# A change to a kernel

A Trainium2 kernel in raw Bass. Each change is traced through the code before it is run; then its result is given, and at the end why.

## The inputs

From the reference program:

~~~python
kernel_name = 'mk_macaron_d1_jaxref_r4_16e6c2'
_drawn_inputs = setup_inputs
def setup_inputs(seed: int=0):
    np.random.seed(seed)
    _w = jnp.asarray
    def _L0_attn_setup():
        import jax, jax.numpy as jnp
        import numpy as np
        B, T, C = (4, 1024, 256)
        H = 16
        LS = 64
        EPS = 1e-06
        def rmsnorm(x, w):
            xf = x.astype(jnp.float32)
            y = xf * jax.lax.rsqrt(jnp.mean(xf * xf, axis=-1, keepdims=True) + EPS)
            return y.astype(x.dtype) * w
        key = jax.random.key(seed)
        k1, k2, k3 = jax.random.split(key, 3)
        x = jax.random.normal(k1, (B, T, C), dtype=jnp.float32)
        w_qkv = jax.random.normal(k2, (C, 3 * C), dtype=jnp.float32) * (1.0 / np.sqrt(C))
        ln_w = jnp.ones((C,), dtype=jnp.float32)
        w_proj = jax.random.normal(k3, (C, C), dtype=jnp.float32) * (1.0 / np.sqrt(C))
        return {'x': x, 'w_qkv': w_qkv, 'ln_w': ln_w, 'w_proj': w_proj}
    _L0_attn_in = _L0_attn_setup()
    def _L0_ffn_setup():
        import jax, jax.numpy as jnp
        import numpy as np
        B, S, H = (4, 512, 256)
        E, K = (8, 2)
        I_R, I_S = (4 * H, 8 * H)
        CAP_FACTOR = 1.25
        SCALE = 1.0
        key = jax.random.key(seed)
        ks = jax.random.split(key, 9)
        std = 0.02
        return {'x': jax.random.normal(ks[0], (B, S, H), jnp.float32), 'router_w': std * jax.random.normal(ks[1], (E, H), jnp.float32), 'rg': std * jax.random.normal(ks[2], (E, H, I_R), jnp.float32), 'ru': std * jax.random.normal(ks[3], (E, H, I_R), jnp.float32), 'rd': std * jax.random.normal(ks[4], (E, I_R, H), jnp.float32), 'sg': std * jax.random.normal(ks[5], (H, I_S), jnp.float32), 'su': std * jax.random.normal(ks[6], (H, I_S), jnp.float32), 'sd': std * jax.random.normal(ks[7], (I_S, H), jnp.float32)}
    _L0_ffn_in = _L0_ffn_setup()
    _d = {'L0_attn_x': _L0_attn_in['x'], 'L0_attn_w_qkv': _L0_attn_in['w_qkv'], 'L0_attn_ln_w': _L0_attn_in['ln_w'], 'L0_attn_w_proj': _L0_attn_in['w_proj'], 'L0_ffn_router_w': _L0_ffn_in['router_w'], 'L0_ffn_rg': _L0_ffn_in['rg'], 'L0_ffn_ru': _L0_ffn_in['ru'], 'L0_ffn_rd': _L0_ffn_in['rd'], 'L0_ffn_sg': _L0_ffn_in['sg'], 'L0_ffn_su': _L0_ffn_in['su'], 'L0_ffn_sd': _L0_ffn_in['sd']}
    _x0 = _d['L0_attn_x']
    _d['L0_attn_x'] = jax.random.normal(jax.random.fold_in(jax.random.key(seed), 1), (2, 2048, 256), dtype=_x0.dtype)
    del _x0
    return _d
def setup_inputs(seed=0):
    import zlib
    import numpy as np
    out = dict(_drawn_inputs(seed))
    spreads = {'L0_attn_ln_w': (1.0, 0.2)}
    factors = {'L0_ffn_router_w': 3.758, 'L0_ffn_rg': 3.293, 'L0_ffn_ru': 3.254, 'L0_ffn_rd': 3.248}
    for name, (base, spread) in spreads.items():
        noise = np.random.default_rng([zlib.crc32(name.encode()), seed]).standard_normal(out[name].shape)
        drawn = base * np.exp(spread * noise) if base else spread * noise
        out[name] = jnp.asarray(drawn.astype(out[name].dtype))
    for name, factor in factors.items():
        out[name] = (out[name] * factor).astype(out[name].dtype)
    return out
~~~

## The kernel

This version passes the check below. Parts that the changes do not touch are left out, as marked.

~~~python
import math
from contextlib import ExitStack
import concourse.bass as bass
from concourse import mybir
F32 = mybir.dt.float32
F32R = mybir.dt.float32r
I32 = mybir.dt.int32
ALU = mybir.AluOpType
ACT = mybir.ActivationFunctionType
AX = mybir.AxisListType.X
P = 128
LN_EPS = 1e-5
# ... lines 13 to 15 left out
GROUP = 64
HD = 16
def wait(eng, semaphore, value):
    if value > 0:
        eng.wait_ge(semaphore, value)
def program(nc, x_in, w_qkv, ln_w, w_proj, router_w, rg, ru, rd, sg, su, sd, out):
    B, S, C = x_in.shape
# ... lines 23 to 28 left out
    KC = C // P
# ... lines 30 to 38 left out
    NH = C // HD
# ... lines 40 to 46 left out
    PAIRS = C // HD // 2
    PARTS = 3
    HROWS = PARTS * HD
# ... lines 50 to 52 left out
    with ExitStack() as ctx:
        def dram(name, shape, dt):
            return nc.dram_tensor(name, shape, dt, kind="Internal").ap()
        def sb(name, shape, dt, on=ctx):
            return on.enter_context(nc.sbuf_tensor(name, shape, dt))
# ... lines 58 to 63 left out
        heads_d = dram("heads_d", [2, 2, PAIRS, PARTS, HD, C], F32)
# ... lines 65 to 73 left out
        ident = sb("ident", [P, P], F32)
# ... lines 75 to 124 left out
        h_s = sb("h_s", [P, 2, SB], F32)
        hh = sb("hh", [P, 2, SB], F32R)
        hl = sb("hl", [P, 2, SB], F32R)
        zn = sb("zn", [P, 2, BT, ROW], F32)
        sb("pad_w0", [P, 40], F32)
        ffn_mem = ExitStack()
        w0 = sb("w0", [P, 2, NCH, PIECE], F32R, ffn_mem)
        xr = sb("xr", [P, 2, MAXT, ROW], F32, ffn_mem)
        eo = sb("eo", [P, 2, MAXT, C], F32, ffn_mem)
        ffn_mem.close()
        att = ExitStack()
        aw = sb("aw", [P, 2, KC, 4 * C], F32R, att)
        raw_att = ExitStack()
        aw_s = sb("aw_s", [P, KC, 4 * C], F32, raw_att)
        raw_att.close()
        k_t = sb("k_t", [2 * HROWS, NH // 2, 2, P], F32R, att)
        q_t = sb("q_t", [2 * HROWS, NH, 2, GROUP], F32R, att)
        qkh = sb("qkh", [P, 2, C], F32R, att)
        qkl = sb("qkl", [P, 2, C], F32R, att)
        lnw = sb("lnw", [P, C], F32, att)
        vv = sb("vv", [P, VDEEP, NH * 64 + 4], F32R, att)
        azn = sb("azn", [P, C], F32, att)
        azh = sb("azh", [P, KC, P], F32R, att)
        azl = sb("azl", [P, KC, P], F32R, att)
        qk = sb("qk", [P, 2, C], F32, att)
        p_s = sb("p_s", [P, NH, GROUP], F32, att)
        smax = sb("smax", [P, NH], F32, att)
# ... lines 152 to 158 stand in the diff
        yl = sb("yl", [P, KC, P], F32R, att)
        half_s = sb("half_s", [P, NH, GROUP // 2], F32, att)
        ssq = sb("ssq", [P, 2], F32, att)
        spare = sb("spare", [P, 1], F32, att)
        qke = sb("qke", [P, 2], F32, att)
        qkr = sb("qkr", [P, 2], F32, att)
        ast = sb("ast", [P, 6], F32, att)
        amv = sb("amv", [P, 2, 2], F32, att)
        ave = sb("ave", [P, 2], F32, att)
        ard = sb("ard", [P, 2], F32, att)
        att.close()
        gate_up_p = psum("gate_up_p", [P, 2, 512])
        out_p = psum("out_p", [P, 2, 512])
        quad = psum("quad", [P, 2, 512])
        misc = psum("misc", [P, 2, 512])
        gate_p = [gate_up_p[:, 0, :], quad[:, 0, :]]
        up_p = [gate_up_p[:, 1, :], quad[:, 1, :]]
        names = """const x_l0 x_l1 gate_full silu_done up_full h_done hh_done down_done hl_done hl_fused h_last hh_last hl_last down_last added_last
            warm x_first ln_first ln_late first_rows first_t first_zh
            eo_done shared_added misc_full misc_free st_in0 st_in1 first_in0 first_in1 first_in2 first_in3 wh_done wh_half wl_done
            ln_st ln_a ln_b ln_c ln_v ln_r ln_m ln_var ln_rstd ln_z zh_done zsv0 zsv1 zin0 zin1 r_in rt rt_in rt_mask rt_gap rt_exp
            rt_slot rt_rows scat0 scat1 xr_in0 xr_in1 meta_done
            sadd0 sadd1 y_sv0 y_sv1 xs_in0 xs_in1 o_sv0 o_sv1 init
            aw_in aw_h aw_l av a_zn a_rs a_qke a_qr a_sub a_t a_zh a_zl a_qk a_v a_sq a_qn a_s
            a_exp a_pt a_ph a_pl a_vh a_vl a_y a_yn a_rt a_rr a_yh a_yl a_o a_x a_pad a_const a_qkt a_qkh a_qkl
            qkh_sv0 qkh_sv1 qkl_sv0 qkl_sv1 heads_in0 heads_in1 a_masked a_max a_rden a_den a_half a_quarter pool_const""".split()
        sm = {n: sem(n) for n in names}
        W = [w0, w1]
        first_in = [sm["first_in0"], sm["first_in1"], sm["first_in2"], sm["first_in3"]]
        FIRST_COUNT = [48, 48, 80, 80]
        FIRST_GROUP = [0, 1, 2, 2, 3, 3, 3, 3]
        FIRST_AT = {0: 2, 1: 4, 2: 6}
        first_bank = lambda h: misc[:, h, :].rearrange("p (k c) -> p k c", k=KC)
        first_half = lambda h: slice(h * SB // 2, (h + 1) * SB // 2)
        x_l = [sm["x_l0"], sm["x_l1"]]
        zsv = [sm["zsv0"], sm["zsv1"]]
        zin = [sm["zin0"], sm["zin1"]]
        st_in = [sm["st_in0"], sm["st_in1"]]
        scat = [sm["scat0"], sm["scat1"]]
        xr_in = [sm["xr_in0"], sm["xr_in1"]]
        sadd = [sm["sadd0"], sm["sadd1"]]
        y_sv = [sm["y_sv0"], sm["y_sv1"]]
        xs_in = [sm["xs_in0"], sm["xs_in1"]]
        o_sv = [sm["o_sv0"], sm["o_sv1"]]
        qkh_sv = [sm["qkh_sv0"], sm["qkh_sv1"]]
        qkl_sv = [sm["qkl_sv0"], sm["qkl_sv1"]]
        heads_in = [sm["heads_in0"], sm["heads_in1"]]
        PH = {"s0": 0, "e": NB, "s1": NB + NEB}
        LEN = {"s0": NB, "e": NEB, "s1": NB}
        def blk(f, phase, b):
            return FB * f + PH[phase] + b
        def chunk(f, phase, b, c):
            return NCH * blk(f, phase, b) + c
        BEHIND = 2
        LAST = chunk(1, "s1", NB - 1, NCH - 1)
# ... lines 214 to 268 left out
        LAG = {"stats": 4, "z": 5, "keys": 6, "probs": 7, "out": 8}
# ... lines 270 to 292 left out
        def vv_at(rows, q, part):
            return vv[rows, q, 0:NH * 64].rearrange("p (j a c) -> p j a c", a=2, c=64)[:, :, part, :]
# ... lines 295 to 301 left out
        def _(pe):
            def split_product(dst, pairs, n):
                k = 0
                for ah, al, bh, bl in pairs:
                    for a, b in ((ah, bh), (ah, bl), (al, bh)):
                        last = pe.matmul(dst, a, b, start=(k == 0), stop=(k == 3 * n - 1))
                        k += 1
                return last
            def gate(n, z, c, buf, ncol):
                w = W[buf]
                wait(pe, sm["silu_done"], bank_before(n) + 1)
                split_product(gate_p[bank_of(n)][:, 0:ncol],
                              [(w[:, 0, c, k * P:(k + 1) * P], w[:, 1, c, k * P:(k + 1) * P],
                                zh[:, z, k, 0:ncol], zl[:, z, k, 0:ncol]) for k in range(KC)], KC).then_inc(sm["gate_full"], 1)
            def up(n, z, c, buf, ncol):
# ... lines 317 to 319 left out
                split_product(up_p[bank_of(n)][:, 0:ncol],
# ... lines 321 to 332 left out
            def down(n, c, buf, out, tiles):
# ... lines 334 to 336 left out
                for i, (a, hi) in enumerate(((hh, 0), (hl, 0), (hh, 1))):
                    for j in range(tiles):
                        o = (j % 2) * C
                        cols = slice(j * P, (j + 1) * P)
                        last = pe.matmul(out[:, j // 2, o:o + C], a[:, par, cols], w[:, hi, :],
# ... lines 342 to 344 left out
            def down_of(f, phase, b, c):
                buf = buf_of(f, unit_of(phase, b))
                if phase == "e":
                    down(chunk(f, phase, b, c), c, buf, out_p if b % 2 == 0 else misc[:, 1:2, :], ETILES[b % 2])
                else:
                    down(chunk(f, phase, b, c), c, buf, out_p, BT)
            def prep_transposes(f, b):
# ... lines 352 to 354 left out
                for k in range(KC):
                    for j in range(BT):
                        last = pe.transpose(misc[:, k, j * P:(j + 1) * P], zn[:, b % 2, j, k * P:(k + 1) * P], ident[:, :])
                last.then_inc(sm["misc_full"], 1)
            def row_transposes(f, b, k):
# ... lines 360 to 362 left out
                for j in range(ETILES[par]):
                    last = pe.transpose(misc[:, 0, j * P:(j + 1) * P], xr[:, par, j, k * P:(k + 1) * P], ident[:, :])
                last.then_inc(sm["misc_full"], 1)
            def router_product(f, b):
                pe.wait_ge(sm["misc_free"], use[(f, "R", "s0", b)])
                th, tl = zh[:, b % 2], zl[:, b % 2]
                for j in range(BT):
                    c = slice(j * P, (j + 1) * P)
                    for k in range(KC):
                        pe.matmul(misc[:, 0, 2 * E * j:2 * E * (j + 1)], th[:, k, c], router[:, k, :, :].rearrange("p a e -> p (a e)"),
                                  start=(k == 0), stop=False)
                        last = pe.matmul(misc[:, 0, 2 * E * j:2 * E * j + E], tl[:, k, c], router[:, k, 0, :],
                                         start=False, stop=(k == KC - 1))
                last.then_inc(sm["misc_full"], 1)
            def route_product(f, k):
# ... lines 378 to 381 left out
                at = misc[:, 0, 0:BT * E].rearrange("p (e t) -> p e t", t=BT)
# ... lines 383 to 413 left out
                    ncol = EBLOCK[b % 2] if phase == "e" else SB
                    ready(f, phase, b)
                    for c in range(NCH):
                        n, buf = chunk(f, phase, b, c), buf_of(f, unit_of(phase, b))
                        loaded(f, phase, b, c)
                        gate(n, b % 2, c, buf, ncol)
                        if phase == "s0" and (b, c) == LAST_ROWS:
                            row_transposes(f, 0, KC - 1)
                        up(n, b % 2, c, buf, ncol)
                        if n == 0:
                            pe.wait_ge(sm["rt_in"], 2)
                            router_product(0, 0)
                        if c == 1:
                            out_free(f, phase, b)
                        prev = chunk_before(f, phase, b, c)
                        if prev:
                            down_of(*prev)
                        if phase == "s0":
                            prep(f, b, c)
                        if phase == "e" and c in ROW_AT and b < NEB - 1:
                            row_transposes(f, b + 1, ROW_AT[c])
            def z_transpose(t, uses):
                pe.wait_ge(sm["a_zn"], t + 1)
                wait(pe, sm["a_rr"], t - 2)
                if uses:
                    pe.wait_ge(sm["misc_free"], max(uses) + 1)
                for k in range(KC):
                    last = pe.transpose(misc[:, 1, k * P:(k + 1) * P], azn[:, k * P:(k + 1) * P], ident[:, :])
                last.then_inc(sm["a_t"], 1)
            def inverse_transposes(t):
                pe.wait_ge(sm["a_rden"], t + 1)
# ... lines 445 to 465 stand in the diff
                    pe.wait_ge(sm["a_pl"], t - 1)
                else:
                    wait(pe, sm["a_qkl"], t)
                for j in range(2):
                    for k in range(KC):
                        o = j * C + k * P
                        last = pe.transpose(misc[:, 0, o:o + P], qk[:, j, k * P:(k + 1) * P], ident[:, :])
                last.then_inc(sm["a_qkt"], 1)
            def prob_transposes(t, z, uses):
                pe.wait_ge(sm["a_exp"], t + 1)
                pe.wait_ge(sm["a_qkl"], z if z is not None else NT)
                pe.wait_ge(sm["a_zl"], z + 1 if z is not None else NT)
                wait(pe, sm["a_rr"], t)
                if uses:
                    pe.wait_ge(sm["misc_free"], max(uses) + 1)
                for j in range(NH // 2):
                    last = pe.transpose(misc[:, j // 4, (j % 4) * P:(j % 4 + 1) * P],
                                        p_s[:, 2 * j:2 * j + 2, :].rearrange("p h d -> p (h d)"), ident[:, :])
                last.then_inc(sm["a_pt"], 1)
            def scores(t, z, out):
                pe.wait_ge(heads_in[t % 2], 48 * (t // 2 + 1))
                if z is not None:
                    pe.wait_ge(sm["a_vl"], z + 1)
                elif out is not None:
                    pe.wait_ge(sm["a_o"], out + 1)
                queries = q_t[:, :, :, :].rearrange("p i a c -> p (i a c)")
                for j in range(NH // 2):
                    o = (j % 4) * P
                    for g, rows in ((1, P), (0, GROUP + 2)):
                        own = slice(GROUP * g, GROUP * g + GROUP)
                        at = (4 * (2 * (j // 4) + g) + j % 4) * P - GROUP * g
                        last = pe.matmul(quad[0:rows, j // 4, o:o + P].rearrange("p (r c) -> p r c", r=2),
                                         queries[:, at:at + rows],
                                         k_t[:, j, :, own], start=(g == 1), stop=True, skip_group_check=(g == 0))
                last.then_inc(sm["a_s"], 1)
            def values(t, z, keys, out):
                if z is None:
                    pe.wait_ge(sm["a_pl"], t + 1)
                if keys is not None:
                    pe.wait_ge(sm["a_masked"], keys + 1)
                elif out is not None:
                    pe.wait_ge(sm["a_o"], out + 1)
                q = t % VDEEP
                for j in range(NH // 2):
                    o = (j % 4) * P
                    dst = quad[0:GROUP + 2, j // 4, o:o + P]
                    vh, vl = (vv[:, q, (2 * j + a) * 64:(2 * j + a) * 64 + GROUP + 2] for a in range(2))
                    pe.matmul(dst, vh, ph[:, j, :], start=True, stop=False)
                    pe.matmul(dst, vh, pl[:, j, :], start=False, stop=False)
                    last = pe.matmul(dst, vl, ph[:, j, :], start=False, stop=True)
                last.then_inc(sm["a_y"], 1)
            def uses_by(f, b, c):
                return [u for (uf, *key), u in use.items() if uf == f and key[0] in "TRM" and key[1] != "e"
                        and STEPS_OF[f][key[-1]][key[0]] < (b, c)]
            def fused_step(s):
                f, phase, b, c = fused_chunk(s)
                z, keys, probs, out, ahead = (tile_at(s, stage) for stage in ("z", "keys", "probs", "out", "stats"))
                buf = buf_of(f, unit_of(phase, b))
                n = chunk(f, phase, b, c)
                pf, pb = prep_block(f, phase, b)
                uses = uses_by(pf, pb, c)
                if c == 0:
                    ready(f, phase, b)
                early_down = z is None or out is None or c == 0
                loaded(f, phase, b, c)
                gate(n, b % 2, c, buf, SB)
                if probs is not None and keys is None:
# ... lines 533 to 546 stand in the diff
                loaded(f, phase, b, c + 1)
                gate(n + 1, b % 2, c + 1, buf, SB)
                if z is not None:
                    head_transposes(z)
                if keys is not None and probs is not None:
                    scores(keys, z, out)
# ... lines 553 to 558 stand in the diff
                    prep(pf, pb, c)
                if probs is not None:
                    values(probs, z, keys, out)
                if c == 0:
# ... lines 563 to 570 stand in the diff
                for s in range(FSTEPS):
                    if s == LAG["stats"]:
                        pe.wait_ge(sm["aw_l"], 1)
                        pe.wait_ge(sm["a_pad"], 2)
                        pe.wait_ge(sm["eo_done"], NEB)
                    fused_step(s)
                pe.wait_ge(sm["a_o"], NT)
            def idle_products(n):
                for _ in range(n):
                    pe.matmul(out_p[:, 1, :], ones[:, :], hh[:, 1, :], start=True, stop=True)
            def first_transposes():
                for j in range(BT):
                    pe.wait_ge(*((sm["first_rows"], j + 1) if j < BT - 1 else (sm["ln_z"], 1)))
                    for k in range(KC):
                        o = k * SB // 2 + j % 2 * P
                        last = pe.transpose(misc[:, j // 2, o:o + P], zn[:, 0, j, k * P:(k + 1) * P], ident[:, :])
                    if j == 1:
                        last.then_inc(sm["first_t"], 1)
                last.then_inc(sm["misc_full"], 1)
            pe.wait_ge(sm["warm"], 1)
            idle_products(8)
            for landed, n in (("x_first", 2), ("ln_st", 2), ("ln_c", 1), ("ln_v", 3)):
                pe.wait_ge(sm[landed], 16 if landed == "x_first" else 1)
                idle_products(n)
            pe.wait_ge(sm["pool_const"], POOL_CONSTS)
            first_transposes()
            idle_products(4)
            blocks(0, "s0", range(NB))
# ... lines 599 to 605 left out
            for j in range(BT):
                pe.wait_ge(sm["hl_last"], j // 2 + 1)
                cols, o = slice(j * P, (j + 1) * P), j % 2 * C
                for i, (a, hi) in enumerate(((hh, 0), (hl, 0), (hh, 1))):
                    last = pe.matmul(out_p[:, j // 2, o:o + C], a[:, par, cols], w[:, hi, :], start=False, stop=(i == 2 and j % 2 == 1))
# ... lines 611 to 613 left out
        def _(act):
            def prep_high(f, b):
# ... lines 616 to 618 left out
                nc.scalar.copy(zh[:, b % 2, :, :], misc[:, :, :]).then_inc(sm["zh_done"], 1)
            def row_high(f, b, k):
# ... lines 621 to 623 left out
                nc.scalar.copy(zh[:, b % 2, k, 0:ncol], misc[:, 0, 0:ncol]).then_inc(sm["zh_done"], 1)
            def first_high(j):
                act.wait_ge(first_in[FIRST_GROUP[j]], FIRST_COUNT[FIRST_GROUP[j]])
                nc.scalar.copy(w0[:, 0, j, :], raw[:, j, :]).then_inc(sm["wh_done"], 1)
            def piece_high(f, u, j):
# ... lines 629 to 634 left out
                else:
                    act.wait_ge(sm["a_o"], NT)
                nc.scalar.copy(W[buf_of(f, u)][:, 0, j, :], stage[:, j % 2, :]).then_inc(sm["wh_done"], 1)
            def half_high(f, b, c):
# ... lines 639 to 641 left out
                nc.scalar.copy(W[buf_of(f, u)][:, 0, j, o:o + HALF_PIECE], stage[:, j % 2, o:o + HALF_PIECE]).then_inc(
# ... lines 643 to 647 left out
            def h_high(n, ncol):
                if n == LAST:
                    act.wait_ge(sm["down_done"], n - 1)
                    for h in range(2):
                        act.wait_ge(sm["h_last"], h + 1)
                        nc.scalar.copy(hh[:, n % 2, last_half(h)], h_s[:, n % 2, last_half(h)]).then_inc(sm["hh_last"], 1)
# ... lines 654 to 656 left out
                nc.scalar.copy(hh[:, n % 2, 0:ncol], h_s[:, n % 2, 0:ncol]).then_inc(sm["hh_done"], 1)
# ... lines 658 to 686 left out
            pairs = misc[:, :, :].rearrange("p b (j c) -> p (b j) c", c=P)
            def heads_high(t):
                act.wait_ge(sm["a_qkt"], t + 1)
                if t:
                    act.wait_ge(qkh_sv[(t - 1) % 2], 64 * ((t - 1) // 2 + 1))
                nc.scalar.copy(qkh[:, :, :], misc[:, 0, :].rearrange("p (j c) -> p j c", j=2)).then_inc(sm["a_qkh"], 1)
            def values_high(t):
                act.wait_ge(sm["a_v"], t + 1)
                wait(act, sm["a_y"], t + 1 - VDEEP)
                for g in range(2):
                    for r in range(2):
                        src = quad[64 * g:64 * g + 64, 1, 0:C].rearrange("p (j r d) -> p j r d", r=2, d=HD)[:, :, r, :]
                        o = 32 * g + HD * r
                        last = nc.scalar.copy(vv_at(slice(64 * r, 64 * r + 64), t % VDEEP, 0)[:, :, o:o + HD], src)
                last.then_inc(sm["a_vh"], 1)
            def fused_step(s):
                f, phase, b, c = fused_chunk(s)
                z, keys, probs, out, ahead = (tile_at(s, stage) for stage in ("z", "keys", "probs", "out", "stats"))
                n = chunk(f, phase, b, c)
                pf, pb = prep_block(f, phase, b)
                if out is not None:
                    act.wait_ge(sm["a_yn"], out + 1)
                    wait(act, sm["a_x"], out)
                    nc.scalar.copy(yh[:, :, :], y_s[:, :, :]).then_inc(sm["a_yh"], 1)
                silu(n, SB)
                if probs is not None:
                    act.wait_ge(sm["a_pt"], probs + 1)
                    wait(act, sm["a_y"], probs)
                    nc.scalar.copy(ph[:, :, :], pairs).then_inc(sm["a_ph"], 1)
                if z is not None:
                    act.wait_ge(sm["a_qk"], z + 1)
                    wait(act, sm["a_qke"], z)
                    wait(act, sm["a_qkt"], z)
                    for j in range(2):
                        nc.scalar.activation(qk[:, j, :], quad[:, 0, j * C:(j + 1) * C], ACT.Square,
                                             accum_out=ssq[:, j:j + 1]).then_inc(sm["a_sq"], 1)
                    values_high(z)
                heads_first = z is not None and c == 0
                if not heads_first:
                    h_high(n, SB)
                silu(n + 1, SB)
                if z is not None:
                    heads_high(z)
                if heads_first:
                    h_high(n, SB)
                if probs is not None:
                    act.wait_ge(sm["a_rt"], probs + 1)
                    wait(act, sm["a_yn"], probs)
                    nc.scalar.copy(rdt[:, :, :], chunks(misc[:, 1, C:2 * C])).then_inc(sm["a_rr"], 1)
                prep(pf, pb, c)
                if 0 <= refill(s) < NCH:
                    piece_high(1, 0, refill(s))
                if keys is not None:
                    nc.scalar.activation(spare[:, :], mhalf[:, 0:1], ACT.Exp)
                h_high(n + 1, SB)
                if ahead is not None:
                    act.wait_ge(sm["a_t"], ahead + 1)
                    wait(act, sm["a_v"], ahead)
                    nc.scalar.copy(azh[:, :, :], chunks(misc[:, 1, 0:C])).then_inc(sm["a_zh"], 1)
                if keys is not None:
                    act.wait_ge(sm["a_sub"], keys + 1)
                    nc.scalar.activation(p_s[:, :, :], p_s[:, :, :], ACT.Exp, scale=float(HD) ** -0.5).then_inc(sm["a_exp"], 1)
                prep(pf, pb, c + 1)
                if 0 <= refill(s) < NCH:
                    piece_high(1, 0, refill(s) + 1)
            def fused():
                for s in range(FSTEPS):
                    if s == 2:
                        act.wait_ge(sm["aw_in"], 48)
                        nc.scalar.copy(aw[:, 0, :, :], aw_s[:, :, :]).then_inc(sm["aw_h"], 1)
                    if s == LAG["stats"]:
                        act.wait_ge(sm["a_pad"], 2)
                        act.wait_ge(sm["a_const"], 1)
# ... lines 760 to 762 left out
            nc.scalar.copy(router[:, :, 0, :], router_s[:, :, :]).then_inc(sm["rt_in"], 1)
            for h, done in ((0, "first_zh"), (1, "zh_done")):
                act.wait_ge(sm["misc_full" if h else "first_t"], 1)
                nc.scalar.copy(zh[:, 0, :, first_half(h)], first_bank(h)).then_inc(sm[done], 1)
# ... lines 767 to 774 left out
        def _(dve):
# ... lines 776 to 778 left out
            def ln_stats(f, b):
                if f == 0:
                    dve.wait_ge(x_l[b % 2], 16 * (b // 2 + 1))
                else:
                    dve.wait_ge(sm["a_o"], BT * (b + 1))
# ... lines 784 to 798 left out
            def ln_var1(f, b):
# ... lines 800 to 805 left out
                v.reciprocal(rec[:, :], both[:, 0, :]).then_inc(sm["ln_r"], 1)
# ... lines 807 to 818 left out
            def prep_low(f, b):
                dve.wait_ge(sm["zh_done"], (NB + KC * NEB) * f + b + 1)
                v.tensor_tensor(zl[:, b % 2, :, :], misc[:, :, :], zh[:, b % 2, :, :], ALU.subtract).then_inc(sm["misc_free"], 1)
            def row_low(f, b, k):
                dve.wait_ge(sm["zh_done"], (NB + KC * NEB) * f + NB + KC * b + k + 1)
                ncol = EBLOCK[b % 2]
                v.tensor_tensor(zl[:, b % 2, k, 0:ncol], misc[:, 0, 0:ncol], zh[:, b % 2, k, 0:ncol],
# ... lines 826 to 833 left out
            def logits(f, b):
                dve.wait_ge(sm["misc_full"], use[(f, "R", "s0", b)] + 1)
                both = misc[:, 0, 0:2 * BT * E].rearrange("p (t a e) -> p t e a", a=2, e=E)
# ... lines 837 to 844 left out
            def expert_row(f, b, j):
                par, q = b % 2, b % 4
                out = out_p if par == 0 else misc[:, 1:2, :]
# ... lines 848 to 880 left out
            def over_experts(t):
                return t[:, :].unsqueeze(2).broadcast_to([P, BT, E])
# ... lines 883 to 907 left out
            def route3(f, k):
                dve.wait_ge(sm["misc_full"], use[(f, "M", k)] + 1)
                at = misc[:, 0, 0:BT * E].rearrange("p (e t) -> p t e", t=BT)
# ... lines 911 to 920 left out
            def route4(f, k):
# ... lines 922 to 924 left out
                then(v.reciprocal(rr[:, par, 0, :], den[:, :]))
# ... lines 926 to 1015 left out
            pairs = misc[:, :, :].rearrange("p b (j c) -> p (b j) c", c=P)
# ... lines 1017 to 1029 left out
            def values_low(t, groups=(0, 1)):
                dve.wait_ge(sm["a_vh"], t + 1)
                q = t % VDEEP
                for g in groups:
                    for r in range(2):
                        src = quad[64 * g:64 * g + 64, 1, 0:C].rearrange("p (j r d) -> p j r d", r=2, d=HD)[:, :, r, :]
                        o = 32 * g + HD * r
                        rows = slice(64 * r, 64 * r + 64)
                        last = v.tensor_tensor(vv_at(rows, q, 1)[:, :, o:o + HD], src, vv_at(rows, q, 0)[:, :, o:o + HD], ALU.subtract)
                if groups[-1]:
                    last.then_inc(sm["a_vl"], 1)
            def qk_normal(t):
                dve.wait_ge(sm["a_qr"], t + 1)
                wait(dve, sm["a_qkt"], t)
                for j in range(2):
                    last = v.scalar_tensor_tensor(out=qk[:, j, :], in0=quad[:, 0, j * C:(j + 1) * C], scalar=qkr[:, j:j + 1],
                                                  in1=lnw[:, :], op0=ALU.mult, op1=ALU.mult)
                last.then_inc(sm["a_qn"], 1)
            def heads_low(t):
                dve.wait_ge(sm["a_qkh"], t + 1)
                if t:
                    dve.wait_ge(qkl_sv[(t - 1) % 2], 32 * ((t - 1) // 2 + 1))
                v.tensor_tensor(qkl[:, :, :], misc[:, 0, :].rearrange("p (j c) -> p j c", j=2), qkh[:, :, :],
                                ALU.subtract).then_inc(sm["a_qkl"], 1)
            def masked(t):
                dve.wait_ge(sm["a_s"], t + 1)
                wait(dve, sm["a_pt"], t)
                wait(dve, sm["a_half"], t)
                v.tensor_tensor(p_s[:, :, :], quad[:, :, :].rearrange("p b (h c) -> p (b h) c", c=GROUP),
                                causal[:, :].unsqueeze(1).broadcast_to([P, NH, GROUP]), ALU.add).then_inc(sm["a_masked"], 1)
            def highest(t):
                dve.wait_ge(sm["a_masked"], t + 1)
                wait(dve, sm["a_sub"], t)
                v.tensor_reduce(smax[:, :], p_s[:, :, :], AX, ALU.max).then_inc(sm["a_max"], 1)
            def outputs(t):
                dve.wait_ge(sm["a_y"], t + 1)
                dve.wait_ge(sm["a_rr"], t + 1)
                wait(dve, sm["a_yl"], t)
                for g in range(2):
                    tokens = slice(GROUP * g, GROUP * g + GROUP)
                    for m in range(4):
                        rows = slice(32 * m, 32 * m + 32)
                        own = quad[32 * g:32 * g + 32, :, m * P + GROUP * g:m * P + GROUP * g + GROUP]
                        last = v.tensor_tensor(y_s[rows, :, tokens], own, rdt[rows, :, tokens], ALU.mult)
                last.then_inc(sm["a_yn"], 1)
            def prob_low(t):
                dve.wait_ge(sm["a_ph"], t + 1)
                v.tensor_tensor(pl[:, :, :], pairs, ph[:, :, :], ALU.subtract).then_inc(sm["a_pl"], 1)
            def row_sums(t):
                dve.wait_ge(sm["a_quarter"], t + 1)
                wait(dve, sm["a_rden"], t)
                v.tensor_reduce(den_a[:, :], half_s[:, :, 0:GROUP // 4], AX, ALU.add).then_inc(sm["a_den"], 1)
# ... lines 1082 to 1088 stand in the diff
            def others(s, second):
                if s >= 0:
                    f, phase, b, c = fused_chunk(s)
                    prep_others(*prep_block(f, phase, b), c + second)
            def fused_step(s):
                f, phase, b, c = fused_chunk(s)
                z, keys, probs, out, ahead = (tile_at(s, stage) for stage in ("z", "keys", "probs", "out", "stats"))
                n = chunk(f, phase, b, c)
                if ahead is not None and c:
                    stats(ahead)
                if s == 0:
                    half_low(0, NEB - 1, NCH - 1)
                prev = before(phase, b) if phase == "s1" or b else ("s1", NB - 1)
                if s == 0:
                    others(s - 1, 0)
                    for j in range(ETILES[1]):
                        expert_row(0, NEB - 1, j)
                elif c == 0:
                    add_shared(0 if prev[0] == "s1" else 1, *prev)
                if out is not None:
                    dve.wait_ge(sm["a_x"], out + 1)
                    v.tensor_tensor(xtile(out), quad[:, 1, C:2 * C], xtile(out), ALU.add).then_inc(sm["a_o"], 1)
                drained = z is None and out is not None
                if drained:
                    h_product(n, SB)
                    if probs is not None:
                        prob_low(probs)
                    fused_low(n)
# ... lines 1117 to 1124 stand in the diff
                if ahead is not None and not c:
                    stats(ahead)
                if probs is not None and not drained:
                    prob_low(probs)
                if z is not None:
                    dve.wait_ge(sm["a_sq"], 2 * z + 2)
                    wait(dve, sm["a_qr"], z)
                    v.tensor_scalar(qke[:, :], ssq[:, :], 1.0 / C, RMS_EPS, ALU.mult, ALU.add).then_inc(sm["a_qke"], 1)
                if probs is not None and not drained:
                    row_sums(probs)
                    inverse_sums(probs)
                heads_first = z is not None and c == 0
                if not heads_first and not drained:
                    h_product(n, SB)
                if z is not None and not heads_first:
                    qk_normal(z)
                    values_low(z)
                elif z is not None:
                    values_low(z, (0,))
                    qk_normal(z)
                    values_low(z, (1,))
                    h_product(n, SB)
                if ahead is not None:
                    normal(ahead)
                if not heads_first and not drained:
                    fused_low(n)
                if z is not None:
# ... lines 1152 to 1158 stand in the diff
                if keys is not None:
                    highest(keys)
                if keys is None or probs is not None:
                    h_product(n + 1, SB)
                banks(s)
                if probs is not None:
                    outputs(probs)
                if ahead is not None:
                    dve.wait_ge(sm["a_zh"], ahead + 1)
                    v.tensor_tensor(azl[:, :, :], chunks(misc[:, 1, 0:C]), azh[:, :, :], ALU.subtract).then_inc(sm["a_zl"], 1)
                fused_low(n + 1)
            def fused():
                for s in range(FSTEPS):
                    if s == 2:
                        dve.wait_ge(sm["aw_h"], 1)
                        v.tensor_tensor(aw[:, 1, :, :], aw_s[:, :, :], aw[:, 0, :, :], ALU.subtract).then_inc(sm["aw_l"], 1)
                    if s == LAG["stats"]:
                        dve.wait_ge(sm["a_const"], 1)
                    fused_step(s)
                others(FSTEPS - 1, 0)
                others(FSTEPS - 1, 1)
            def first_ln():
                for h, landed in ((0, sm["x_first"]), (1, x_l[0])):
                    dve.wait_ge(landed, 16)
                    for j in (2 * h, 2 * h + 1):
                        last = v.bn_stats(st[:, j, :], xtile(j))
                last.then_inc(sm["ln_st"], 1)
# ... lines 1186 to 1198 left out
                v.reciprocal(rec[:, :], vare[:, 0, 0, :]).then_inc(sm["ln_r"], 1)
# ... lines 1200 to 1220 left out
            for h, done in ((0, "first_zh"), (1, "zh_done")):
                dve.wait_ge(sm[done], 1)
# ... lines 1223 to 1241 left out
        def _(pool):
# ... lines 1243 to 1248 left out
            g.memset(ident[:, :], 0.0)
# ... lines 1250 to 1252 left out
            g.affine_select(out=ident[:, :], in_=ident[:, :], compare_op=ALU.not_equal, fill=1.0, base=0,
# ... lines 1254 to 1263 left out
            for dst, src, args in ((tok[:, :], itok[:, 0:NT], dict(pattern=[[P, NT]], base=0, channel_multiplier=1)),
# ... lines 1265 to 1267 left out
                then(g.tensor_copy(dst, src))
            assert k[0] == POOL_CONSTS, k[0]
            def attention_pads():
                pool.wait_ge(sm["aw_l"], 1)
                g.memset(q_t[:, :, 1, :].bitcast(F32), 0.0).then_inc(sm["a_pad"], 1)
                pool.wait_ge(sm["a_pad"], 1)
                g.memset(k_t[:, :, :, :].bitcast(F32), 0.0).then_inc(sm["a_pad"], 1)
                pool.wait_ge(sm["a_pad"], 2)
            def attention_consts():
                for par in range(2):
                    pool.wait_ge(sadd[par], SADD[par] * XB)
                g.memset(vv[:, :, :].bitcast(F32), 0.0).then_inc(sm["a_const"], 1)
                pool.wait_ge(sm["a_const"], 1)
# ... lines 1281 to 1288 left out
            def row_halves(t):
                pool.wait_ge(sm["a_exp"], t + 1)
# ... lines 1291 to 1295 left out
            def fused_step(s):
                f, phase, b, c = fused_chunk(s)
                z, keys, probs, out, ahead = (tile_at(s, stage) for stage in ("z", "keys", "probs", "out", "stats"))
                n = chunk(f, phase, b, c)
                if out is not None:
                    pool.wait_ge(sm["a_yh"], out + 1)
                    g.tensor_tensor(yl[:, :, :], y_s[:, :, :], yh[:, :, :], ALU.subtract).then_inc(sm["a_yl"], 1)
                if probs is not None:
                    row_halves(probs)
# ... lines 1305 to 1312 left out
                if 0 <= refill(s) < NCH:
                    pool.wait_ge(sm["a_qkl"], z + 1)
                    piece_low(refill(s))
                if keys is not None:
                    pool.wait_ge(sm["a_max"], keys + 1)
                    g.tensor_tensor(p_s[:, :, :], p_s[:, :, :],
                                    smax[:, :].unsqueeze(2).broadcast_to([P, NH, GROUP]), ALU.subtract).then_inc(sm["a_sub"], 1)
# ... lines 1320 to 1392 left out
        def _(sp):
# ... lines 1394 to 1440 left out
            def init_slots(f, i):
                sp.dma_start(slots_d[f].rearrange("(t p) c -> p t c", p=P)[:, i * INIT_TILES:(i + 1) * INIT_TILES, :],
                             empty[:, :].unsqueeze(1).broadcast_to([P, INIT_TILES, ROW])).then_inc(sm["init"], 16)
            def save_heads(t, src, done, landed, parts):
                par = t % 2
                sp.wait_ge(done, t + 1)
# ... lines 1447 to 1451 left out
            def load_heads(t):
# ... lines 1453 to 1455 left out
                sp.wait_ge(sm["a_pad"], 2)
# ... lines 1457 to 1464 left out
            def fused():
# ... lines 1466 to 1469 left out
                sp.dma_start(lnw[:, :], ln_w.rearrange("(a c) -> a c", a=1).broadcast_to([P, C])).then_inc(sm["aw_in"], 16)
# ... lines 1471 to 1474 left out
                for s in range(FSTEPS):
# ... lines 1476 to 1499 left out
                    if z is not None:
                        save_heads(z, qkh, sm["a_qkh"], qkh_sv, ((0, 2), (0, 1)))
                        save_heads(z, qkl, sm["a_qkl"], qkl_sv, ((1,), (2,)))
# ... lines 1503 to 1609 left out
~~~

## The check

Each version is built for the chip and then run in the instruction-level simulator with its race detector on. The run must end, and the outputs must be finite and agree with the reference within bounds. A version can fail by a data race, a semaphore race, a deadlock, NaN or inf, wrong values, a read of memory that it has not written, or a refusal by the build. The simulator fills memory that was never written with NaN and refuses most reads of bytes that still belong to an earlier tile.

## Change 1, to the kernel above

~~~diff
--- before.py
+++ after.py
@@ -152,7 +152,7 @@
         ph = sb("ph", [P, NH // 2, P], F32R, att)
         pl = sb("pl", [P, NH // 2, P], F32R, att)
         den_a = sb("den_a", [P, NH], F32, att)
-        rden = sb("rden", [P, NH, HD], F32, att)
+        rden = sb("rden", [P, NH], F32, att)
         rdt = sb("rdt", [P, KC, P], F32, att)
         y_s = sb("y_s", [P, KC, P], F32, att)
         yh = sb("yh", [P, KC, P], F32R, att)
@@ -445,21 +445,29 @@
                 pe.wait_ge(sm["a_pl"], t + 1)
                 for k in range(KC):
                     o = C + k * P
-                    last = pe.transpose(misc[:, 1, o:o + P], rden[:, NH // KC * k:NH // KC * (k + 1), :].rearrange("p h d -> p (h d)"), ident[:, :])
+                    last = pe.transpose(misc[:, 1, o:o + P], rden[:, NH // KC * k:NH // KC * (k + 1)].unsqueeze(2).broadcast_to([P, NH // KC, HD]), ident[:, :])
                 last.then_inc(sm["a_rt"], 1)
             def project(t):
                 pe.wait_ge(sm["a_yl"], t + 1)
                 split_product(quad[:, 1, C:2 * C], [(yh[:, k, :], yl[:, k, :], aw[:, 0, k, 3 * C:4 * C], aw[:, 1, k, 3 * C:4 * C])
                                                     for k in range(KC)], KC).then_inc(sm["a_x"], 1)
-            def qkv(t, out):
-                if out is None:
-                    pe.wait_ge(sm["a_zl"], t + 1)
-                    wait(pe, sm["a_masked"], t - 1)
-                for dst, c0, c1, done in ((quad[:, 0, :], 0, 2 * C, "a_qk"), (quad[:, 1, 0:C], 2 * C, 3 * C, "a_v")):
-                    if c0 and out is not None:
-                        pe.wait_ge(sm["a_o"], out + 1)
-                    split_product(dst, [(azh[:, k, :], azl[:, k, :], aw[:, 0, k, c0:c1], aw[:, 1, k, c0:c1])
-                                        for k in range(KC)], KC).then_inc(sm[done], 1)
+            def qk_product(t, out, ks):
+                if 0 in ks:
+                    if out is None:
+                        pe.wait_ge(sm["a_zl"], t + 1)
+                        wait(pe, sm["a_masked"], t - 1)
+                    else:
+                        pe.wait_ge(sm["a_yn"], out + 1)
+                for k in ks:
+                    for i, (a, hi) in enumerate(((azh, 0), (azh, 1), (azl, 0))):
+                        last = pe.matmul(quad[:, 0, :], a[:, k, :], aw[:, hi, k, 0:2 * C], start=(k == 0 and i == 0), stop=(k == KC - 1 and i == 2))
+                if KC - 1 in ks:
+                    last.then_inc(sm["a_qk"], 1)
+            def v_product(t, out):
+                if out is not None:
+                    pe.wait_ge(sm["a_o"], out + 1)
+                split_product(quad[:, 1, 0:C], [(azh[:, k, :], azl[:, k, :], aw[:, 0, k, 2 * C:3 * C], aw[:, 1, k, 2 * C:3 * C])
+                                                for k in range(KC)], KC).then_inc(sm["a_v"], 1)
             def head_transposes(t):
                 pe.wait_ge(sm["a_qn"], t + 1)
                 if t >= 2:
@@ -533,14 +541,15 @@
                     prob_transposes(probs, z, uses)
                 if early_down:
                     down_of(*chunk_before(f, phase, b, c))
-                if out is not None and keys is not None:
+                if probs is not None and keys is not None:
                     prob_transposes(probs, z, uses)
+                if z is not None:
+                    qk_product(z, out, range(0, 1))
                 if out is not None:
                     project(out)
                 if z is not None:
-                    qkv(z, out)
-                if probs is not None and out is None:
-                    prob_transposes(probs, z, uses)
+                    qk_product(z, out, range(1, KC))
+                    v_product(z, out)
                 up(n, b % 2, c, buf, SB)
                 if not early_down:
                     down_of(*chunk_before(f, phase, b, c))
@@ -553,6 +562,8 @@
                 if probs is not None:
                     inverse_transposes(probs)
                 up(n + 1, b % 2, c + 1, buf, SB)
+                if keys is not None and probs is None:
+                    scores(keys, z, out)
                 if any(block_at(pf, step, pb, c) is not None for step in ("T", "R", "M")):
                     wait(pe, sm["a_rr"], probs + 1 if probs is not None else upto(s, -LAG["probs"]))
                     wait(pe, sm["a_qkl"], upto(s, 1 - LAG["z"]))
@@ -563,8 +574,6 @@
                     out_free(f, phase, b)
                 down_of(f, phase, b, c)
                 assert all(block_at(pf, step, pb, c + 1) is None for step in ("T", "R", "M"))
-                if keys is not None and probs is None:
-                    scores(keys, z, out)
                 if ahead is not None:
                     z_transpose(ahead, uses_by(pf, pb, c + 1))
             def fused():
@@ -1082,7 +1091,7 @@
             def inverse_sums(t):
                 dve.wait_ge(sm["a_den"], t + 1)
                 wait(dve, sm["a_rt"], t)
-                v.reciprocal(rden[:, :, :], den_a[:, :].unsqueeze(2).broadcast_to([P, NH, HD])).then_inc(sm["a_rden"], 1)
+                v.reciprocal(rden[:, :], den_a[:, :]).then_inc(sm["a_rden"], 1)
             def banks(s):
                 f, phase, b, c = fused_chunk(s)
                 prep_banks(*prep_block(f, phase, b), c)
@@ -1117,8 +1126,6 @@
                     if probs is not None:
                         row_sums(probs)
                         inverse_sums(probs)
-                    if keys is not None:
-                        masked(keys)
                 if s:
                     others(s - 1, 0)
                     others(s - 1, 1)
@@ -1152,7 +1159,7 @@
                     heads_low(z)
                 if keys is not None and probs is None:
                     h_product(n + 1, SB)
-                if keys is not None and not drained:
+                if keys is not None:
                     masked(keys)
                 if heads_first:
                     fused_low(n)
~~~

### Trace

1. Hunks in order.
 - `rden` shrinks from [P, NH, HD] to [P, NH].
 - `inverse_transposes` feeds PE a stride-0 view of `rden`.
 - `qkv` is split into `qk_product(ks)` (`quad` bank 0) and `v_product` (bank 1, columns 0:C), with a new wait on `a_yn`.
 - PE `fused_step`: `prob_transposes` runs before the products whenever probs and keys exist, and the k=0 part of `qk_product` runs before `project`.
 - The first `scores` (probs None) moves from after `down_of` to just after `up(n + 1)`.
 - `inverse_sums` writes 16 columns.
 - DVE: the drained `masked` call goes, and the later one now serves every step.

2. `rden` values. `v.reciprocal(rden[:, :], den_a[:, :])` has [P, 16] on both sides, in SBUF, fp32. PE reads `rden[:, 8k:8k+8].unsqueeze(2).broadcast_to([P, 8, 16])`: for k=0, columns 0..15 are head 0 and 112..127 are head 7; for k=1, heads 8 to 15. That is the element sequence the old (h d) view gave. The write follows `wait(dve, sm["a_rt"], t)` and the read follows `a_rden >= t + 1`. Both directions are ordered.

3. Is the operand legal? Dim 0 steps one partition and the later dims are [1, 8] and [0, 16], element steps inside the partition, which the Trainium skill's SBUF page allows. The free size is 128, and the output is fp32 in one bank. The step of 0 is on a source only. The skill does not say whether a transpose's input may carry two free dims or a zero step; `scores` passes a 3-D operand to `matmul`, which shows only the moving side. This remains a builder risk that no printed line confirms.

4. Layout. `rden` loses 960 bytes, so `rdt`, `y_s`, `yh`, `yl`, `half_s` and the small tensors slide down. Could one land on `w0`, `xr` or `eo`? They slide only into bytes formerly owned by `rden`, or by one another. With `NH=16`, `KC=2`, the bytes before `den_a` are aw 16384, k_t 8192, q_t 8192, qkh and qkl 4096, lnw 1024, azn/azh/azl 3072, qk 2048, p_s 4096, smax 64, ph and pl 8192, which is 55360 plus `vv` at 4112 per slot. The `VDEEP` and `MAXT` lines are left out. From `PE` use, values are kept from z to probs two steps later, which suggests three slots and about 67.7 KB. The ffn tensors appear to end near 62 to 66 KB. In addition, the work from `LAG["stats"]` on sits behind PE's `eo_done` wait and DVE's `a_const`, the latter following `sadd`. No new overlap emerges.

5. Steady step, for example s=12: z=7, keys=6, probs=5, out=4, taking `tile_at` as s minus the lag. PE runs gate, `down_of`, `prob_transposes(5)`, `qk_product(7, 4, k=0)`, `project(4)`, k=1, `v_product`. Who still reads `quad` bank 0? `masked(5)` and `outputs(4)` ran in step 11, and `outputs(4)` raises `a_yn` to 5. The new wait is `a_yn >= 5`. `values(4)` on PE precedes it in order. Bank 0 is free.

6. `azl` for k=0: no `a_zl` wait stands in `qk_product` when out exists. `prob_transposes(5, z=7)` just before it waits `a_zl >= 8`, and DVE's `a_zl` follows `a_zh >= 8`. Both `azh` and `azl` have landed. Their next overwrite on ACT waits `a_v >= ahead` (8), raised by `v_product(7)`. `azl` is rewritten after that `a_zh`. Closed in both directions.

7. Accumulation. The bank 0 group opens at k=0 with start on i=0 and stops at k=1, i=2. `project` between them writes `quad[:, 1, C:2C]`; by the skill's PSUM page its `first_mm` clears only its own 2 KiB bank. Bank 0's bits survive. `v_product` restarts bank 1 after `project` has stopped and `a_o >= 5` shows DVE has read it. The three-product sum is the same, in the same order: high-high, high-low, low-high. Output is 512 fp32 columns, one bank.

8. Bank collisions around this: ACT's Square reads bank 0 only after `a_qk`, raised at k=1, while `v_product` writes bank 1. DVE's `a_o` addition reads bank 1 while k=1 writes bank 0. Different banks.

9. Fill steps. s=5: z=0, out None, `a_zl >= 1`. s=6: z=1, `a_zl >= 2`; that signal is at the end of DVE step 5, after `qk_normal(0)` and `values_low(0)`. s=7: z=2, probs=0, out None; `prob_transposes(0, 2)` now precedes the product. It waits `a_exp >= 1`, `a_qkl >= 2`, `a_zl >= 3`, all produced in step 6, so `misc` is free of tile 1's heads and tile 2's z transpose. Then `a_masked >= 1` lets bank 0 be overwritten. ACT waits `a_pt` before `a_qk`, matching the new PE order. No cycle.

10. Moved `scores(0)` at s=6: waits `heads_in` 48 and `a_vl >= 2`. DVE reaches `values_low(1)` after at most `h_product(n)`, whose `up(n)` PE has issued. DVE's `h_product(n + 1)` precedes `masked(0)` and needs `up(n + 1)`, which is still before `scores`. Does `heads_in` need the `down_of` that now comes later? The load's body is partly left out; in all later steps `scores` already stands before that `down_of`. `a_vl` also covers the `quad` readers, with `qk_normal(1)` earlier on DVE. No printed dependency closes a loop.

11. Drain, s=NT+5: z None, keys=NT-1, probs=NT-2, out=NT-3. DVE previously did `masked` right after `inverse_sums`; now it follows `others(s - 1, ...)`, which consumes the previous step's prep. PE: `scores` waits `a_o`, then `inverse_transposes`, `up(n + 1)`, prep, and `values` waits `a_masked >= NT`. DVE reaches `masked` before `h_product(n + 1)` and `banks(s)`, so it needs nothing PE issues after `values`. `masked` keeps `a_pt` and `a_half`, protecting `p_s` against PE and Pool. At s=NT+6 keys is None, and the untouched branch does `prob_transposes`. Exactly one `masked` per tile, so counts remain.

12. Weighing: the riskiest new access is the k=0 product into `quad` bank 0 before `project`, closed by `pe.wait_ge(sm["a_yn"], out + 1)` and, for its operands, by `pe.wait_ge(sm["a_zl"], z + 1 ...)` in `prob_transposes`. The remaining doubt is the builder's acceptance of the broadcast transpose input, then left-out load waits. The forecast is a pass.

Verdict before the run: it passes the check (chance of passing: 80 in 100).

### Result

The version was refused by the build.

~~~text
AssertionError: matmul: the stationary operand (lhsT) lowers to [[16, 128], [1, 8], [0, 16]], which must be a [K, M] pattern with exactly one free dimension (got 3 dims including the partition dim); slice or rearrange lhsT so its free dims merge (the compiler back end: "RHS AP can only have one free dimension")
  line 609, in _: fused()
  line 585, in fused: fused_step(s)
  line 563, in fused_step: inverse_transposes(probs)
  line 448, in inverse_transposes: last = pe.transpose(misc[:, 1, o:o + P], rden[:, NH // KC * k:NH // KC * (k + 1)].unsqueeze(2).broadcast_to([P, NH // KC, HD]), ident[:, :])
~~~

## Trying a fix

Step 3 raised the question but left it open. The message refuses the `pe.transpose` line in `inverse_transposes`: its input is the stationary operand. `[16, 128]` is 128 partitions of the narrowed 16-column `rden`, `[1, 8]` eight heads, `[0, 16]` sixteen repeats. Eight advancing steps and a zero step cannot merge into one free dimension. The 3-D operand in `scores` is moving, so it was no precedent. PE needs 128 evenly stepped columns. One transpose per head would have one free dimension, but its 16-row outputs would start off the 0/32/64/96 boundaries; making `rden` the moving operand would not transpose it. The repeats must therefore stand in SBUF, as the old reciprocal wrote them. The three `rden` lines return together; the reordering and split products stay.

~~~diff
--- before.py
+++ after.py
@@ -153,5 +153,5 @@
         pl = sb("pl", [P, NH // 2, P], F32R, att)
         den_a = sb("den_a", [P, NH], F32, att)
-        rden = sb("rden", [P, NH], F32, att)
+        rden = sb("rden", [P, NH, HD], F32, att)
         rdt = sb("rdt", [P, KC, P], F32, att)
         y_s = sb("y_s", [P, KC, P], F32, att)
@@ -446,5 +446,5 @@
                 for k in range(KC):
                     o = C + k * P
-                    last = pe.transpose(misc[:, 1, o:o + P], rden[:, NH // KC * k:NH // KC * (k + 1)].unsqueeze(2).broadcast_to([P, NH // KC, HD]), ident[:, :])
+                    last = pe.transpose(misc[:, 1, o:o + P], rden[:, NH // KC * k:NH // KC * (k + 1), :].rearrange("p h d -> p (h d)"), ident[:, :])
                 last.then_inc(sm["a_rt"], 1)
             def project(t):
@@ -1092,5 +1092,5 @@
                 dve.wait_ge(sm["a_den"], t + 1)
                 wait(dve, sm["a_rt"], t)
-                v.reciprocal(rden[:, :], den_a[:, :]).then_inc(sm["a_rden"], 1)
+                v.reciprocal(rden[:, :, :], den_a[:, :].unsqueeze(2).broadcast_to([P, NH, HD])).then_inc(sm["a_rden"], 1)
             def banks(s):
                 f, phase, b, c = fused_chunk(s)
~~~

The wide `rden` gives a stationary pattern of 128 adjacent columns, and the allocation returns to the passing layout. No semaphore count changes. The build stopped before the reordering was simulated, so a hidden fault there is the remaining risk: the early k=0 product, the moved first `scores`, or the later drained `masked`. Their printed waits, `a_yn`, `a_zl`, `a_vl` and `a_masked`, appear to order them; left-out load waits keep some doubt. A pass is likely. Chance of passing: 86 in 100.

The patched version passed the check.

The run confirms that the wide `rden` cures the fault and that the reordered products pass with it; no chip ran it, and no hunk was tested alone. Given up are the narrow `rden` and its 16-column reciprocal. "16-row outputs would start off the 0/32/64/96 boundaries" holds for odd heads only. "The repeats must therefore stand in SBUF" is too strong: repeating after a narrow transpose was not excluded.

## Why change 1 failed

The rule, outside the DoubleRow modes, is that the stationary operand, once its free dims have merged, has exactly one free dimension. The build's message states it, and `out = in.T @ identity` on the Trainium skill's TensorE page makes a transpose's input that operand. Two free dims of nonzero step merge when the outer step equals the inner step times the inner count. Before the change, steps of 16 over 8 heads and 1 over `HD` met that and merged.

On a chip. The build refuses this version, so no program exists and nothing reaches a chip.

The trace in hindsight. The trace went wrong at step 3, which left the deciding question open, and at step 12, whose forecast of a pass did not hold. Step 3 asked whether the operand was legal, noted that `scores` passes its 3-D operand on the moving side, and then left the doubt as "a builder risk that no printed line confirms". It rested on the SBUF rule for later dims and on the source being free to repeat, but neither makes a pattern of two free dims fit the stationary slot.

The printed code points at the limit without proving it: `prob_transposes` merges with `"p h d -> p (h d)"`, and `scores` merges `queries` to one free dim before slicing it.

Step 4's 55360 bytes recount correctly. Its three slots and its "62 to 66 KB" end of the ffn tensors are guesses, since `VDEEP`, `MAXT`, `NCH` and `PIECE` are not printed. The ordering that steps 5 to 11 trace agrees with the patched version, which keeps those hunks and passed.

To carry over. When a change hands a broadcast or reshaped view to a transpose or matmul, decide first which operand is stationary and write out its [step, count] list; the build here requires its free dims to merge into one, and a step of 0 inside a step of 1 does not merge.
